# A change to a kernel

A Trainium2 kernel in raw Bass. Each change is traced through the code before it is run; then its result is given, and at the end why.

## The inputs

From the reference program:

~~~python
kernel_name = 'mk_macaron_d1_jaxref_r8_b293f8'
~~~

The reference program's inputs, by name, type and shape:

~~~text
L0_attn_x: float32 [2, 2048, 128]
L0_attn_rope_cos: float32 [508, 4]
L0_attn_rope_sin: float32 [508, 4]
L0_attn_wq: float32 [128, 128]
L0_attn_wk: float32 [128, 128]
L0_attn_wv: float32 [128, 128]
L0_attn_wo: float32 [128, 128]
L0_attn_q_norm_w: float32 [8]
L0_attn_k_norm_w: float32 [8]
L0_ffn_gate_w: float32 [8, 128]
L0_ffn_w_gate: float32 [8, 128, 176]
L0_ffn_w_up: float32 [8, 128, 176]
L0_ffn_w_down: float32 [8, 176, 128]
L0_ffn_sw_gate: float32 [128, 176]
L0_ffn_sw_up: float32 [128, 176]
L0_ffn_sw_down: float32 [176, 128]
L0_ffn_shared_gate_w: float32 [1, 128]
~~~

## The kernel

This version passes the check below. Parts that the changes do not touch are left out, as marked.

~~~python
from contextlib import ExitStack
import concourse.bass as bass
from concourse import mybir
F32 = mybir.dt.float32
F32R = mybir.dt.float32r
BF16 = mybir.dt.bfloat16
ALU = mybir.AluOpType
ACT = mybir.ActivationFunctionType
AX = mybir.AxisListType
P = 128
D = 128
BATCH, SEQ = 2, 2048
T = BATCH * SEQ
NT = T // P
BLK = 512
NB = T // BLK
TPB = BLK // P
BPS = SEQ // BLK
E = 8
I = 176
R = (E + 1) * I
CH = -(-R // P)
TAIL = R - (CH - 1) * P
TAIL_UP = P // 2
assert 0 < TAIL <= TAIL_UP and E * I <= (CH - 1) * P
HEADS, HD = 16, 8
HD1 = HD + 1
BH = BATCH * HEADS
PATCH = 508
KT = SEQ // P
LN_EPS, RMS_EPS = 1e-5, 1e-6
# ... lines 32 to 37 stand in the diff
KR = len(PAIRS) * HD
MR = 3
MROW = KR
KS = KR + MR
HALF = P // 2
assert KS <= HALF
HI, LO = 0, 1
PASSES = [(HI, HI), (HI, LO), (LO, HI)]
def flat(a):
    return a[:] if len(a.shape) == 2 else a[:].rearrange("p c d -> p (c d)")
def prime(eng, *sems):
    for s in sems:
        eng.sem_inc(s, PRIME)
def build(nc, x_in, rope_cos, rope_sin, wq, wk, wv, wo, q_norm_w, k_norm_w, gate_w, w_gate, w_up,
# ... lines 52 to 54 left out
    out_dram = out.rearrange("b (n p) d -> p (b n) d", p=P)
    q_rows = nc.dram_tensor("q_rows", (BH, HD, 3, SEQ), BF16).ap()
    k_rows = nc.dram_tensor("k_rows", (BH, HD, 3, SEQ), BF16).ap()
    sum_rows = nc.dram_tensor("sum_rows", (BH, HD1, SEQ), F32).ap()
    comb_rows = [nc.dram_tensor("comb_rows" + tag, (E + 1, T), F32).ap() for tag in ("1", "3")]
    nc.disable_value_cache = True
    with ExitStack() as ctx:
        def sb(name, shape, dt=F32):
            return ctx.enter_context(nc.sbuf_tensor(name, shape, dt))
        def sem(name):
            return ctx.enter_context(nc.semaphore(name))
        ps = ctx.enter_context(nc.psum_tensor("ps", [P, 8, BLK], F32))
        x = sb("x", [P, NT, D])
        stats = sb("stats", [P, NT, 6])
# ... lines 69 to 75 stand in the diff
        head_mean = sb("head_mean", [P, HEADS])
        swap = sb("swap", [P, P])
        rank = sb("rank", [P, E])
        gateT = [sb("gateT" + part, [P, P], F32R) for part in ("_hi", "_lo")]
        wqT = [sb("wqT" + part, [P, D], F32R) for part in ("_hi", "_lo")]
        wkT = [sb("wkT" + part, [P, D], F32R) for part in ("_hi", "_lo")]
        wvT = [sb("wvT" + part, [P, D], F32R) for part in ("_hi", "_lo")]
        woT = sb("woT", [P, D])
        norm_w = sb("norm_w", [P, 2])
        rope = sb("rope", [P, 2, BLK])
        logits = sb("logits", [P, NT, E + 1])
        v = sb("v", [P, BATCH, HEADS, KT, HD])
        combT = v[0:E + 1].rearrange("p b h t d -> p (b h t d)")
        q_head = [sb(f"q_head{i}", [P, SEQ], BF16) for i in range(BUFS)]
        k_head = [sb(f"k_head{i}", [P, SEQ], BF16) for i in range(BUFS)]
# ... lines 91 to 106 stand in the diff
        qk_stored = [sem(f"qk_stored{i}") for i in range(2)]
        qkv_phase(nc, sem, ps, xnT, (wqT, wkT, wvT), norm_w, head_mean, swap, rope, ident, v,
                  q_rows, k_rows, q_head, k_head, qk_loaded, qk_stored)
        with ExitStack() as sums_ctx:
            def kept(name, shape, dt=F32):
                return sums_ctx.enter_context(nc.sbuf_tensor("at_" + name, shape, dt))
            sums_stored = sem("sums_stored")
            o_loaded = [sem(f"o_loaded{b}") for b in range(BATCH)]
            o = kept("o", [P, BPS, BLK])
            den = kept("den", [P, BLK])
            inv = kept("inv", [P, BLK])
            late = Late(sem, kept, ps, x, stats, xnT, ident, gateT, logits, rank, combT, comb_rows[1], woT,
                        block_rows, sum_rows, o, den, inv, o_loaded)
# ... lines 120 to 126 stand in the diff
    consts = sem("ld_consts")
    filled = sem("ld_filled")
    turned = sem("ld_turned")
    copied = sem("ld_copied")
    lows = sem("ld_lows")
    with ExitStack() as tmp:
        def tb(name, shape, dt=F32):
            return tmp.enter_context(nc.sbuf_tensor(name, shape, dt))
        raw = tb("ld_raw", [P, 4, D])
# ... lines 136 to 144 left out
        def _(sp):
            sp.dma_start(ident[:], g["c_ident"]).then_inc(consts, 16)
            for i, w in enumerate(("wq", "wk", "wv", "wo")):
                sp.dma_start(raw[:, i, :], g[w]).then_inc(consts, 16)
# ... lines 149 to 160 left out
            w_loaded, loaded = g["w_loaded"], g["loaded"]
            for i, (routed, shared) in enumerate((("w_gate", "sw_gate"), ("w_up", "sw_up"))):
                sp.dma_start(raw_w[i][:, 0:E * I].rearrange("h (e i) -> h e i", e=E),
                               g[routed].rearrange("e h i -> h e i")).then_inc(w_loaded[i], 16)
                sp.dma_start(raw_w[i][:, E * I:R], g[shared]).then_inc(w_loaded[i], 16)
            tail_up = (CH - 1) * P + TAIL_UP
# ... lines 167 to 173 stand in the diff
            sp.dma_start(down[0:I - P, full + 1, :], g["sw_down"][P:I, :]).then_inc(w_loaded[2], 16)
            sp.dma_start(g["block_rows"][:], g["c_block_rows"]).then_inc(loaded, 16)
            sp.dma_start(g["head_mean"][:], g["c_head_mean"]).then_inc(loaded, 16)
            sp.dma_start(g["swap"][:], g["c_swap"]).then_inc(loaded, 16)
            sp.dma_start(g["rank"][:], g["c_rank"]).then_inc(loaded, 16)
            sp.wait_ge(consts, 16 * 15)
# ... lines 180 to 190 left out
        def _(pe):
            pe.wait_ge(consts, 16 * 15)
            for i in range(4):
                pe.transpose(ps[:, i, 0:D], raw[:, i, :], ident[:]).then_inc(turned, 1)
            pe.transpose(ps[:, 4, 0:E + 1], raw_gate[:], ident[0:E + 1, 0:E + 1]).then_inc(turned, 1)
            pe.matmul(ps[:, 5, 0:2], dim_rows[:], raw_nw[:], start=True, stop=True).then_inc(turned, 1)
            for i in range(2):
                for n in range(TPB):
                    last = pe.transpose(ps[0:HD // 2, 6 + i, n * P:(n + 1) * P], raw_rope[:, i, n, :], ident[:])
                last.then_inc(turned, 1)
            pe.wait_ge(lows, 4)
            for i in range(2):
                pe.wait_ge(copied, 7 + i)
                pe.matmul(ps[:, i, :], pair_rows[:, i, :], ropeT[:, i, :], start=True, stop=True).then_inc(turned, 1)
        @block.vector
        def _(dve):
# ... lines 207 to 221 left out
            dve.wait_ge(turned, 6)
# ... lines 223 to 240 left out
def norm_phase(nc, sem, tag, ps, x, stats, xnT, ident, gateT=None, logits=None,
               weights=(), late=None):
# ... lines 243 to 246 left out
    turned = sem(tag + "_turned")
    rounded = sem(tag + "_rounded")
# ... lines 249 to 252 left out
    kept = sem(tag + "_kept")
    TURNED, SCORED, BACK, BANKS = 0, 3, 5, 3
    NE = E + 1
    with ExitStack() as tmp:
        def tb(name, shape):
            return tmp.enter_context(nc.sbuf_tensor(f"{tag}_{name}", shape, F32))
# ... lines 259 to 267 left out
        xn = tb("xn", [P, 2, TPB, D])
# ... lines 269 to 271 left out
        def _(dve):
# ... lines 273 to 285 left out
            def low(b):
                dve.wait_ge(rounded, b + 1)
                cols = slice(b * BLK, (b + 1) * BLK)
                dve.tensor_tensor(xnT[LO][:, cols], ps[:, TURNED + b % BANKS, :], xnT[HI][:, cols].bitcast(F32),
                                  ALU.subtract).then_inc(rest, 1)
            for b in range(NB):
                if b >= 2:
                    dve.wait_ge(turned, b - 1)
# ... lines 294 to 302 left out
        def _(pe):
            def route(b):
                pe.wait_ge(rest, b + 1)
                if b >= 2:
                    pe.wait_ge(scored_kept, b - 1)
                for n, (wp, xp) in enumerate(PASSES):
                    last = pe.matmul(ps[:, SCORED + b % 2, :], gateT[wp][:], xnT[xp][:, b * BLK:(b + 1) * BLK],
                                     start=(n == 0), stop=(n == len(PASSES) - 1))
                last.then_inc(scored, 1)
            def turn_back(b):
                pe.wait_ge(scored_kept, b + 1)
                if b >= 2:
                    pe.wait_ge(kept, b - 1)
                for j in range(TPB):
                    last = pe.transpose(ps[:, BACK + b % 2, j * NE:(j + 1) * NE], scoresT[:, b % 2, j * P:(j + 1) * P],
                                        ident[0:NE, 0:NE])
                last.then_inc(back, 1)
            for b in range(NB + 4):
                if b < NB:
# ... lines 322 to 326 left out
                    last.then_inc(turned, 1)
# ... lines 328 to 332 left out
        def _(act):
            act.wait_ge(step, 7)
            act.activation(std[:], var[:], ACT.Sqrt).then_inc(rooted, 1)
            for b in range(NB + 4):
                if b < NB:
                    act.wait_ge(turned, b + 1)
                    act.activation(xnT[HI][:, b * BLK:(b + 1) * BLK], ps[:, TURNED + b % BANKS, :], ACT.Copy).then_inc(rounded, 1)
                if gateT is not None and 2 <= b < NB + 2:
                    n = b - 2
                    act.wait_ge(scored, n + 1)
# ... lines 343 to 350 stand in the diff
                    n = b - 4
                    act.wait_ge(back, n + 1)
                    act.activation(logits[:, n * TPB:(n + 1) * TPB, :],
                                   ps[:, BACK + n % 2, 0:TPB * NE].rearrange("p (n e) -> p n e", e=NE),
                                   ACT.Copy).then_inc(kept, 1)
        @block.gpsimd
        def _(pool):
            for i, (raw, parts, _, _) in enumerate(weights):
                pool.wait_ge(w_rounded, i + 1)
                for c in range(0, CH * P, W_PIECE):
                    cols = slice(c, c + W_PIECE)
# ... lines 362 to 368 left out
def routing_phase(nc, sem, tag, ps, logits, rank, ident, combT, comb_rows, comb_stored):
# ... lines 370 to 373 left out
    turned = sem(tag + "_turned")
    kept = [sem(f"{tag}_kept{i}") for i in range(2)]
    NE = E + 1
    BANKS = 4
    with ExitStack() as tmp:
        def tb(name, shape, dt=F32):
            return tmp.enter_context(nc.sbuf_tensor(f"{tag}_{name}", shape, dt))
# ... lines 381 to 384 left out
        first = tb("first", [P, NT, E])
# ... lines 386 to 393 left out
        def _(dve):
# ... lines 395 to 401 left out
            dve.tensor_tensor(ex[:], lg, wide(top[:, 0, :]), ALU.subtract).then_inc(shifted, 1)
# ... lines 403 to 424 left out
            for b in range(1, NB, 2):
                dve.wait_ge(turned, b + 1)
                dve.tensor_copy(combT[:, b * BLK:(b + 1) * BLK],
                                ps[0:NE, b % BANKS, :]).then_inc(kept[1], 1)
        @block.scalar
        def _(act):
# ... lines 431 to 433 left out
            for b in range(0, NB, 2):
                act.wait_ge(turned, b + 1)
                act.activation(combT[:, b * BLK:(b + 1) * BLK],
                               ps[0:NE, b % BANKS, :], ACT.Copy).then_inc(kept[0], 1)
        @block.tensor
        def _(pe):
            pe.wait_ge(split, 1)
            for b in range(NB):
                if b >= BANKS:
                    pe.wait_ge(kept[b % 2], (b - BANKS) // 2 + 1)
                for j in range(TPB):
                    last = pe.transpose(ps[0:NE, b % BANKS, j * P:(j + 1) * P], comb[:, b * TPB + j, :], ident[:])
                last.then_inc(turned, 1)
        @block.sync
        def _(sp):
            for n in range(NB // 2):
                cols = slice(2 * n * BLK, 2 * (n + 1) * BLK)
# ... lines 451 to 470 stand in the diff
        cuts = [0] + [r for r in range(1, rows[c]) if (c * P + r) % I == 0] + [rows[c]]
        pieces.append([(a, b, (c * P + a) // I) for a, b in zip(cuts, cuts[1:])])
    def cw_count(n):
        return 16 * sum(len(pieces[m % CH]) for m in range(n % CW, n + 1, CW))
    with ExitStack() as tmp:
        def tb(name, shape, dt=F32):
            return tmp.enter_context(nc.sbuf_tensor(f"{tag}_{name}", shape, dt))
# ... lines 478 to 607 stand in the diff
                blk, c = divmod(n, CH)
                for a, b, expert in pieces[c]:
                    row = comb_rows[expert:expert + 1, blk * BLK:(blk + 1) * BLK]
                    sp.dma_start(cw[a:b, n % CW, :], row.broadcast_to([b - a, BLK])).then_inc(cw_loaded[n % CW], 16)
            def store(blk):
                sp.wait_ge(added, blk + 1 + PRIME)
                sp.dma_start(out_dram[:, blk * TPB:(blk + 1) * TPB, :],
                             x[:, blk * TPB:(blk + 1) * TPB, :]).then_inc(stored, 16)
# ... lines 616 to 625 stand in the diff
                    beside.store_comb(sp, 1)
                    sp.wait_ge(comb_stored, 16 * 2)
                load(n)
                if out_dram is not None and n >= 2 * CH - 1 and n % CH == CH - 1:
                    store(n // CH - 1)
            if out_dram is not None:
                store(NB - 1)
            if out_dram is not None:
                sp.wait_ge(stored, 16 * NB)
def qkv_phase(nc, sem, ps, xnT, weights, norm_w, head_mean, swap, rope, ident, v, q_rows, k_rows,
# ... lines 636 to 657 left out
    ORDER = turned_blocks + [n for n in range(NB) if n not in turned_blocks]
# ... lines 659 to 665 left out
    with ExitStack() as tmp:
        def tb(name, shape, dt=F32):
            return tmp.enter_context(nc.sbuf_tensor("qk_" + name, shape, dt))
# ... lines 669 to 675 left out
        parts = tb("parts", [P, 2, 2, 3, BLK], BF16)
        block = tmp.enter_context(nc.Block())
        @block.tensor
        def _(pe):
            def project(m):
                cols = ORDER[m] * BLK
                for i in range(2):
                    if m >= 2:
                        pe.wait_ge(normed, 2 * (m - 2) + i + 1)
                    for n, (wp, xp) in enumerate(PASSES):
                        last = pe.matmul(ps[:, QK + 2 * (m % 2) + i, :], weights[i][wp][:], xnT[xp][:, cols:cols + BLK],
                                         start=(n == 0), stop=(n == len(PASSES) - 1))
                    last.then_inc(projected, 1)
            def project_v(m):
                if m >= 1:
                    pe.wait_ge(v_kept, m)
                for j in range(TPB):
                    tokens = slice(ORDER[m] * BLK + j * P, ORDER[m] * BLK + (j + 1) * P)
# ... lines 694 to 697 left out
            def mean(m):
                if m >= 1:
                    pe.wait_ge(rooted, m)
                for i in range(2):
                    pe.wait_ge(squared, 2 * m + i + 1)
                    for j in range(TPB):
                        at = (i * TPB + j) * HEADS
# ... lines 705 to 775 left out
        def _(dve):
            def split(m):
                par = m % 2
# ... lines 779 to 786 left out
            for m in range(NB):
                par = m % 2
# ... lines 789 to 834 left out
def load_head(sp, q, k, q_rows, k_rows, loaded):
    for base in (HALF, 0):
        for part in range(3):
            first = PAIRS.index((part, 0))
            times = 3 - part
            rows = slice(base + first * HD, base + (first + times) * HD)
# ... lines 841 to 843 left out
SUM_DMAS = BPS
ROWS_OF_BATCH = HEADS * BPS
def load_sums(sp, b, sum_rows, o, den, loaded):
    heads = sum_rows[b * HEADS:(b + 1) * HEADS]
    sp.dma_start(den[b * ROWS_OF_BATCH:(b + 1) * ROWS_OF_BATCH, :],
                 heads[:, HD, :].rearrange("h (n t) -> h n t", n=BPS)).then_inc(loaded, 16)
    for n in range(BPS):
        sp.dma_start(o[:, n, :], heads[:, 0:HD, n * BLK:(n + 1) * BLK]).then_inc(loaded, 16)
def attention_phase(nc, sem, kept, ps, v, identb, q, k, vals, q_rows, k_rows, qk_loaded, qk_stored,
# ... lines 853 to 857 left out
    AHEAD, LAG = 2, 9
    TURNS = BH - AHEAD
    SRING = 3
    MRING = 2
    VSTEPS = 4
# ... lines 863 to 881 left out
    def entry(h, g, c, last=False):
        return 1 + h * ENTRIES + g * CHUNKS + c + (1 if g > TURN_MAXIMA and not last else 0)
    def bank(i, g, c, last=False):
# ... lines 885 to 887 left out
    with ExitStack() as tmp:
# ... lines 889 to 895 left out
        prob = tmp.enter_context(nc.sbuf_tensor("at_prob", [P, PROBS, CHUNKS, BLK], F32))
        block = tmp.enter_context(nc.Block())
        S, M, O = 0, SRING, SRING + 2 * MRING
        @block.gpsimd
        def _(pool):
# ... lines 901 to 903 left out
            def split(h, i):
                at = h * VSTEPS
# ... lines 906 to 935 left out
        def _(sp):
# ... lines 937 to 944 left out
            def turn(h, i):
                place_maxima(h + 1, (i + 1) % BUFS)
                sp.wait_ge(weighed, (h + 1) * KT + PRIME)
                load_head(sp, q[i], k[i], q_rows[h + BUFS], k_rows[h + BUFS], qk_loaded[i])
                store_sums(h)
# ... lines 950 to 970 left out
        def _(act):
# ... lines 972 to 986 left out
            def turn(h, i, last=False):
# ... lines 988 to 1006 left out
        def _(pe):
            def maxima(h, i, j):
# ... lines 1009 to 1011 left out
                at = M + 2 * (j // 2 % MRING) + j % 2
# ... lines 1013 to 1028 left out
            def weigh(h, i, g, half, last=False):
# ... lines 1030 to 1039 left out
            def turn(h, i, loads=None, last=False):
# ... lines 1041 to 1082 left out
        def _(dve):
            def reduce(h, i, j):
                dve.wait_ge(max_scored, h * PAIRS_OF_HEAD + j + 1)
                at = M + 2 * (j % MRING)
                dve.tensor_reduce(mx[i][:, j // 2, j % 2:j % 2 + 1], ps[:, at:at + 2, :].rearrange("p a t -> p (a t)"),
                                  AX.X, ALU.max).then_inc(max_reduced, 1)
            def turn(h, i, last=False):
                for j in range(2, PAIRS_OF_HEAD):
                    reduce(h, i, j)
                if not last:
                    for j in range(2):
                        reduce(h + 1, (i + 1) % BUFS, j)
                dve.wait_ge(max_reduced, (h + 1) * PAIRS_OF_HEAD)
                if not (isinstance(h, int) and h < BUFS):
                    dve.wait_ge(max_split, (h - BUFS + 1) * VSTEPS)
                dve.tensor_reduce(neg[i][:], mx[i][:], AX.X, ALU.max, negate=True).then_inc(max_found, 1)
# ... lines 1099 to 1107 left out
            dve.wait_ge(values_placed, BH)
# ... lines 1109 to 1112 left out
class Late:
    def __init__(self, sem, kept, ps, x, stats, xnT, ident, gateT, logits, rank, combT, comb_rows, woT,
                 block_rows, sum_rows, o, den, inv, o_loaded):
        self.ps, self.x, self.stats, self.xnT, self.ident = ps, x, stats, xnT, ident
        self.gateT, self.logits, self.rank, self.combT, self.comb_rows = gateT, logits, rank, combT, comb_rows
# ... lines 1118 to 1123 left out
        self.added = sem("lt_added")
# ... lines 1125 to 1127 left out
        self.turned = sem("lt_turned")
        self.high = sem("lt_high")
        self.low = sem("lt_low")
# ... lines 1131 to 1133 left out
        self.logits_kept = sem("lt_logits_kept")
        self.chained = sem("lt_chained")
        self.shifted = sem("lt_shifted")
        self.exped = sem("lt_exped")
        self.split = sem("lt_split")
        self.comb_turned = sem("lt_comb_turned")
        self.comb_kept = sem("lt_comb_kept")
        self.comb_stored = sem("lt_comb_stored")
# ... lines 1142 to 1148 stand in the diff
        self.top = kept("top", [P, 6, NH])
        self.comb = kept("comb", [P, NH, E + 1])
        self.count = 0
    def tiles(self, b):
        return slice(b * NT // BATCH, (b + 1) * NT // BATCH)
    def load_sums(self, sp, b):
        load_sums(sp, b, self.sum_rows, self.o, self.den, self.o_loaded[b])
    def invert(self, dve, b):
        rows = rows_of(b * BPS)
        dve.wait_ge(self.o_loaded[b], 16 * (1 + BPS))
        dve.reciprocal(self.inv[rows, :], self.den[rows, :]).then_inc(self.inverted, 1)
    def spread_out(self, pe, blk, bank, ring):
        pe.wait_ge(self.inverted, blk // BPS + 1)
        if blk >= ring:
            pe.wait_ge(self.divided, blk - ring + 1)
        pe.matmul(self.ps[:, bank, :], self.block_rows[rows_of(blk), blk, :], self.inv[rows_of(blk), :],
                  start=True, stop=True).then_inc(self.spread, 1)
    def divide(self, dve, blk, bank):
        dve.wait_ge(self.spread, blk + 1)
        if blk >= 2:
            dve.wait_ge(self.projected, blk - 1)
        dve.tensor_tensor(self.oT[:, blk % 2, :], self.o[:, blk % BPS, :], self.ps[:, bank, :],
                          ALU.mult).then_inc(self.divided, 1)
    def project(self, pe, blk, bank, ring):
        pe.wait_ge(self.divided, blk + 1)
        if blk >= ring:
            pe.wait_ge(self.added, blk - ring + 1)
        for j in range(TPB):
            last = pe.matmul(self.ps[:, bank, j * D:(j + 1) * D], self.oT[:, blk % 2, j * P:(j + 1) * P], self.woT[:],
                             start=True, stop=True)
        last.then_inc(self.projected, 1)
    def add(self, dve, blk, bank):
        dve.wait_ge(self.projected, blk + 1)
        tiles = self.x[:, blk * TPB:(blk + 1) * TPB, :].rearrange("p n d -> p (n d)")
        dve.tensor_tensor(tiles, self.ps[:, bank, :], tiles, ALU.add).then_inc(self.added, 1)
        dve.wait_ge(self.added, blk + 1)
        for j in range(blk * TPB, (blk + 1) * TPB):
            last = dve.bn_stats(self.stats[:, j, :], self.x[:, j, :])
        last.then_inc(self.step, 1)
    def vary(self, dve, b):
# ... lines 1189 to 1191 left out
        at = b * (BPS + 7) + BPS
        dve.wait_ge(self.step, at)
        dve.tensor_tensor(total, even[:, :, 1], odd[:, :, 1], ALU.add).then_inc(self.step, 1)
        dve.tensor_tensor(diff, even[:, :, 1], odd[:, :, 1], ALU.subtract).then_inc(self.step, 1)
        dve.tensor_tensor(within, even[:, :, 2], odd[:, :, 2], ALU.add).then_inc(self.step, 1)
        dve.wait_ge(self.step, at + 3)
        dve.scalar_tensor_tensor(between, diff, 0.25, diff, ALU.mult, ALU.mult).then_inc(self.step, 1)
        dve.tensor_scalar(spread, within, 1.0 / D, LN_EPS, ALU.mult, ALU.add).then_inc(self.step, 1)
# ... lines 1200 to 1209 left out
    def normalize(self, dve, blk):
        if blk >= 2:
            dve.wait_ge(self.turned, blk - 1)
        for j in range(TPB):
            n = blk * TPB + j
            last = dve.tensor_scalar(self.xn[:, blk % 2, j, :], self.x[:, n, :], self.small[:, 3, n:n + 1],
                                     self.small[:, 8, n:n + 1], ALU.subtract, ALU.mult)
        last.then_inc(self.normed, 1)
    def turn(self, pe, blk, bank, ring):
        pe.wait_ge(self.normed, blk + 1)
        if blk >= ring:
            pe.wait_ge(self.logits_kept, blk - ring + 1)
        for j in range(TPB):
            last = pe.transpose(self.ps[:, bank, j * P:(j + 1) * P], self.xn[:, blk % 2, j, :], self.ident[:])
        last.then_inc(self.turned, 1)
    def keep_high(self, act, blk, bank):
        act.wait_ge(self.turned, blk + 1)
        act.activation(self.xnT[HI][:, blk * BLK:(blk + 1) * BLK], self.ps[:, bank, :], ACT.Copy).then_inc(self.high, 1)
    def keep_low(self, dve, blk, bank):
        cols = slice(blk * BLK, (blk + 1) * BLK)
        dve.wait_ge(self.high, blk + 1)
        dve.tensor_tensor(self.xnT[LO][:, cols], self.ps[:, bank, :], self.xnT[HI][:, cols].bitcast(F32),
                          ALU.subtract).then_inc(self.low, 1)
    def score(self, pe, blk, bank):
        pe.wait_ge(self.low, blk + 1)
        for n, (wp, xp) in enumerate(PASSES):
            last = pe.matmul(self.ps[:, bank, :], self.gateT[wp][:], self.xnT[xp][:, blk * BLK:(blk + 1) * BLK],
                             start=(n == 0), stop=(n == len(PASSES) - 1))
        last.then_inc(self.scored, 1)
    def keep_scores(self, act, blk, bank):
        act.wait_ge(self.scored, blk + 1)
        if blk >= 1:
            act.wait_ge(self.back, blk)
        act.activation(self.scoresT[:], self.ps[0:E + 1, bank, :], ACT.Copy).then_inc(self.scored_kept, 1)
    def turn_back(self, pe, blk, bank):
        NE = E + 1
        pe.wait_ge(self.scored_kept, blk + 1)
        for j in range(TPB):
            last = pe.transpose(self.ps[:, bank, j * NE:(j + 1) * NE], self.scoresT[:, j * P:(j + 1) * P],
                                self.ident[0:NE, 0:NE])
        last.then_inc(self.back, 1)
    def keep_logits(self, act, blk, bank):
        NE = E + 1
        act.wait_ge(self.back, blk + 1)
        act.activation(self.logits[:, blk * TPB:(blk + 1) * TPB, :],
                       self.ps[:, bank, 0:TPB * NE].rearrange("p (n e) -> p n e", e=NE), ACT.Copy).then_inc(self.logits_kept, 1)
# ... lines 1256 to 1265 left out
    def route(self, dve, b, stage):
        NE, NH = E + 1, NT // BATCH
        ex, prob, key, first, both, rest = [self.wide[:, i, :, :] for i in range(6)]
# ... lines 1269 to 1306 left out
    def turn_comb(self, pe, blk, bank, ring):
        pe.wait_ge(self.split, blk // BPS + 1)
        if blk >= ring:
            pe.wait_ge(self.comb_kept, blk - ring + 1)
        for j in range(TPB):
            last = pe.transpose(self.ps[0:E + 1, bank, j * P:(j + 1) * P], self.comb[:, blk % BPS * TPB + j, :], self.ident[:])
        last.then_inc(self.comb_turned, 1)
    def keep_comb(self, dve, blk, bank):
        dve.wait_ge(self.comb_turned, blk + 1)
        dve.tensor_copy(self.combT[:, blk * BLK:(blk + 1) * BLK], self.ps[0:E + 1, bank, :]).then_inc(self.comb_kept, 1)
    def store_comb(self, sp, b):
        cols = slice(b * SEQ, (b + 1) * SEQ)
        sp.wait_ge(self.comb_kept, (b + 1) * BPS)
        sp.dma_start(self.comb_rows[:, cols], self.combT[:, cols]).then_inc(self.comb_stored, 16)
    def tail_pe(self, pe, at, M):
        if at in (4, 5, 7, 9):
            blk = (4, 5, 7, 9).index(at)
            self.spread_out(pe, blk, M + blk % 2, 2)
        if at in (6, 8, 10, 12):
            blk = (6, 8, 10, 12).index(at)
            self.project(pe, blk, M + 2 + blk % 2, 2)
        if 19 <= at < 19 + BPS:
            self.turn(pe, at - 19, M + at - 19, BPS)
        if 22 <= at < 22 + BPS:
# ... lines 1331 to 1338 stand in the diff
        if 20 <= at < 20 + BPS:
            self.keep_high(act, at - 20, M + at - 20)
        if 23 <= at < 23 + BPS:
            self.keep_scores(act, at - 23, M + at - 23)
        if 25 <= at < 25 + BPS:
            self.keep_logits(act, at - 25, M + at - 25)
# ... lines 1345 to 1347 left out
    def tail_dve(self, dve, M):
        self.invert(dve, 0)
        for blk in range(BPS + 1):
# ... lines 1351 to 1356 left out
        for blk in range(BPS):
            self.normalize(dve, blk)
            if blk >= 1:
                self.keep_low(dve, blk - 1, M + blk - 1)
        self.keep_low(dve, BPS - 1, M + BPS - 1)
        for stage in range(6):
# ... lines 1363 to 1418 stand in the diff
        "L0_ffn_shared_gate_w"]
def _constants():
    import numpy as np
    row = np.arange(P)
    col = np.arange(CH * P)
    expert = np.tile(np.arange(E + 1), 3)
# ... lines 1425 to 1456 left out
~~~

## The check

Each version is built for the chip and then run in the instruction-level simulator with its race detector on. The run must end, and the outputs must be finite and agree with the reference within bounds. A version can fail by a data race, a semaphore race, a deadlock, NaN or inf, wrong values, a read of memory that it has not written, or a refusal by the build. The simulator fills memory that was never written with NaN and refuses most reads of bytes that still belong to an earlier tile.

## Change 1, to the kernel above

~~~diff
--- before.py
+++ after.py
@@ -32,6 +32,7 @@
 BUFS = 3
 PROBS = 4
 W_DMAS = (3, 2, 3)
+W_AFTER = (1, 2, 5)
 PRIME = 1
 W_PIECE = 208
 PAIRS = [(0, 0), (0, 1), (0, 2), (1, 0), (1, 1), (2, 0)]
@@ -69,7 +70,7 @@
         xnT = [sb("xnT" + part, [P, T], F32R) for part in ("_hi", "_lo")]
         wgate = [sb("wgate" + part, [P, CH * P], F32R) for part in ("_hi", "_lo")]
         wup = [sb("wup" + part, [P, CH * P], F32R) for part in ("_hi", "_lo")]
-        wdown = sb("wdown", [P, CH, D])
+        wdown = [sb("wdown" + part, [P, CH, D], F32R) for part in ("_hi", "_lo")]
         ident = sb("ident", [P, P])
         identb = sb("identb", [P, P], BF16)
         block_rows = sb("block_rows", [P, NB, P])
@@ -91,16 +92,16 @@
         vals = [sb(f"vals{i}", [P, KT, 32]) for i in range(BUFS)]
         with ExitStack() as weights_ctx:
             raw_w = [weights_ctx.enter_context(nc.sbuf_tensor("raw_" + w, [P, CH * P], F32))
-                     for w in ("wgate", "wup")] + [flat(wdown)]
+                     for w in ("wgate", "wup", "wdown")]
             w_loaded = [sem("ld_" + w) for w in ("wgate", "wup", "wdown")]
             loaded = sem("ld_loaded")
             load_phase(nc, sem, sb, locals())
             norm_phase(nc, sem, "n1", ps, x, stats, xnT, ident, gateT, logits,
-                       weights=list(zip(raw_w, (wgate, wup), w_loaded, W_DMAS)),
-                       late=((loaded, 16 * 4), (w_loaded[2], 16 * W_DMAS[2])))
+                       weights=list(zip(raw_w, (wgate, wup, wdown), w_loaded, W_DMAS)),
+                       late=((loaded, 16 * 4),))
         comb_stored = sem("r1_comb_stored")
         routing_phase(nc, sem, "r1", ps, logits, rank, ident, combT, comb_rows[0], comb_stored)
-        expert_phase(nc, sem, "e1", ps, x, xnT, wgate, wup, wdown, comb_rows[0], comb_stored, ident,
+        expert_phase(nc, sem, "e1", ps, x, xnT, wgate, wup, wdown, comb_rows[0], comb_stored, ident, q_head,
                      stats=stats)
         norm_phase(nc, sem, "n2", ps, x, stats, xnT, ident)
         qk_loaded = [sem(f"qk_loaded{i}") for i in range(BUFS)]
@@ -120,7 +121,7 @@
             attention_phase(nc, sem, kept, ps, v, identb, q_head, k_head, vals, q_rows, k_rows, qk_loaded,
                             qk_stored, sum_rows, sums_stored, late)
             expert_phase(nc, sem, "e3", ps, x, xnT, wgate, wup, wdown, comb_rows[1], late.comb_stored, ident,
-                         out_dram=out_dram, beside=late, sums_stored=sums_stored)
+                         q_head, out_dram=out_dram, beside=late, sums_stored=sums_stored)
 def load_phase(nc, sem, sb, g):
     ps, ident, raw_w = g["ps"], g["ident"], g["raw_w"]
     x_loaded = [sem(f"ld_x_loaded{i}") for i in range(4)]
@@ -167,7 +168,7 @@
             sp.dma_start(raw_w[0][:, tail_up:tail_up + TAIL], g["sw_up"][:, I - TAIL:I]).then_inc(w_loaded[0], 16)
             full = E * I // P
             assert full * P == E * I and (CH - full - 1) * P < I <= (CH - full) * P
-            down = raw_w[2].rearrange("p (c d) -> p c d", c=CH)
+            down = raw_w[2][:].rearrange("p (c d) -> p c d", c=CH)
             sp.dma_start(down[:, 0:full, :],
                            g["w_down"].rearrange("e i h -> (e i) h").rearrange("(c p) h -> p c h", p=P)).then_inc(w_loaded[2], 16)
             sp.dma_start(down[:, full, :], g["sw_down"][0:P, :]).then_inc(w_loaded[2], 16)
@@ -343,8 +344,8 @@
                     if n >= 2:
                         act.wait_ge(back, n - 1)
                     act.activation(scoresT[:, n % 2, :], ps[0:NE, SCORED + n % 2, :], ACT.Copy).then_inc(scored_kept, 1)
-                if 1 <= b < 1 + len(weights):
-                    raw, parts, arrived, dmas = weights[b - 1]
+                if len(weights) and b in W_AFTER:
+                    raw, parts, arrived, dmas = weights[W_AFTER.index(b)]
                     act.wait_ge(arrived, 16 * dmas)
                     act.activation(flat(parts[HI]), raw[:], ACT.Copy).then_inc(w_rounded, 1)
                 if gateT is not None and b >= 4:
@@ -451,20 +452,22 @@
                 for i in range(2):
                     sp.wait_ge(kept[i], n + 1)
                 sp.dma_start(comb_rows[:, cols], combT[:, cols]).then_inc(comb_stored, 16)
-def expert_phase(nc, sem, tag, ps, x, xnT, wgate, wup, wdown, comb_rows, comb_stored, ident, stats=None,
+def expert_phase(nc, sem, tag, ps, x, xnT, wgate, wup, wdown, comb_rows, comb_stored, ident, room, stats=None,
                  out_dram=None, beside=None, sums_stored=None):
     gated = sem(tag + "_gated")
     upped = sem(tag + "_upped")
     silued = sem(tag + "_silued")
     weighted = sem(tag + "_weighted")
     downed = sem(tag + "_downed")
+    product = sem(tag + "_product")
+    rounded = sem(tag + "_rounded")
     hidden_ready = sem(tag + "_hidden_ready")
     summed_kept = sem(tag + "_summed_kept")
     turned = sem(tag + "_turned")
     added = sem(tag + "_added")
     stored = sem(tag + "_stored")
     rows = [P] * (CH - 1) + [TAIL]
-    CW = 8
+    CW, HIDDENS, DOWN_AFTER = 8, BUFS, 3
     cw_loaded = [sem(f"{tag}_cw_loaded{c}") for c in range(CW)]
     pieces = []
     for c in range(CH):
@@ -478,130 +481,129 @@
         cw = tb("cw", [P, CW, BLK])
         silu = tb("silu", [P, 2, BLK])
         part = tb("part", [P, 2, BLK])
-        hidden = tb("hidden", [P, 2, BLK])
+        hidden = [[room[i][:, m * SEQ // 2:(m + 1) * SEQ // 2].bitcast(F32R) for i in range(HIDDENS)] for m in (HI, LO)]
         yT = tb("yT", [P, BLK])
         block = tmp.enter_context(nc.Block())
-        GATE, UP, SIDE, Y, YT = 0, 2, 4, 6, 7
-        def over_blocks(first, turn):
-            first()
-            for blk in range(NB):
-                turn(blk, blk % 2, blk == NB - 1)
+        GATE, UP, Y, YT = 0, 2, 6, 7
+        UPS = 4 if beside is None else 3
+        SIDE = (UP + 3, YT)
+        N = NB * CH
         @block.tensor
         def _(pe):
-            def up(blk, par, c):
-                n, i, cols = blk * CH + c, (par + c) % 2, slice(c * P, (c + 1) * P)
-                tokens = bass.ds(blk * BLK, BLK)
-                if not (isinstance(n, int) and n < 2):
-                    pe.wait_ge(hidden_ready, n - 1)
-                for bank, w, done in ((GATE, wgate, gated), (UP, wup, upped))[:1 if c == CH - 1 else 2]:
-                    for m, (wp, xp) in enumerate(PASSES):
-                        last = pe.matmul(ps[:, bank + i, :], w[wp][:, cols], xnT[xp][:, tokens],
-                                         start=(m == 0), stop=(m == len(PASSES) - 1))
-                    last.then_inc(done, 1)
-            def down(blk, par, c):
-                pe.wait_ge(hidden_ready, blk * CH + c + 1)
+            def up(n):
+                blk, c = divmod(n, CH)
+                cols, tokens = slice(c * P, (c + 1) * P), slice(blk * BLK, (blk + 1) * BLK)
+                if n >= 2:
+                    pe.wait_ge(product if (n - 2) % CH == CH - 1 else silued, n - 1)
+                for m, (wp, xp) in enumerate(PASSES):
+                    last = pe.matmul(ps[:, GATE + n % 2, :], wgate[wp][:, cols], xnT[xp][:, tokens],
+                                     start=(m == 0), stop=(m == len(PASSES) - 1))
+                last.then_inc(gated, 1)
+                if c == CH - 1:
+                    return
+                if n >= UPS:
+                    pe.wait_ge(hidden_ready, n - UPS + 1)
+                for m, (wp, xp) in enumerate(PASSES):
+                    last = pe.matmul(ps[:, UP + n % UPS, :], wup[wp][:, cols], xnT[xp][:, tokens],
+                                     start=(m == 0), stop=(m == len(PASSES) - 1))
+                last.then_inc(upped, 1)
+            def down(n):
+                blk, c = divmod(n, CH)
+                pe.wait_ge(hidden_ready, n + 1)
                 if c == 0:
                     pe.wait_ge(summed_kept, blk + PRIME)
-                pe.matmul(ps[:, Y, :], wdown[0:rows[c], c, :], hidden[0:rows[c], (par + c) % 2, :],
-                          start=(c == 0), stop=(c == CH - 1)).then_inc(downed, 1)
-            def first():
-                for c in range(3):
-                    up(0, 0, c)
-                down(0, 0, 0)
-            def turn(blk, par, last):
-                for c in range(3, CH + 3):
-                    if c < CH:
-                        up(blk, par, c)
-                    elif not last:
-                        up(blk + 1, 1 - par, c - CH)
-                    if c - 2 < CH:
-                        down(blk, par, c - 2)
-                    elif not last:
-                        down(blk + 1, 1 - par, c - 2 - CH)
+                for m, (wp, hp) in enumerate(PASSES):
+                    last = pe.matmul(ps[:, Y, :], wdown[wp][0:rows[c], c, :], hidden[hp][n % HIDDENS][0:rows[c], :],
+                                     start=(c == 0 and m == 0), stop=(c == CH - 1 and m == len(PASSES) - 1))
+                last.then_inc(downed, 1)
+            for s in range(N + DOWN_AFTER + 1):
+                if s < N:
+                    up(s)
+                if DOWN_AFTER <= s < N + DOWN_AFTER:
+                    down(s - DOWN_AFTER)
+                if beside is not None:
+                    beside.beside_pe(pe, s, SIDE)
+                blk, c = divmod(s - DOWN_AFTER - 1, CH)
+                if c == CH - 1 and blk >= 0:
+                    pe.wait_ge(summed_kept, blk + 1 + PRIME)
+                    pe.wait_ge(added, blk + PRIME)
                     if beside is not None:
-                        beside.beside_pe(pe, blk * CH + c, SIDE)
-                pe.wait_ge(summed_kept, blk + 1 + PRIME)
-                pe.wait_ge(added, blk + PRIME)
-                for j in range(TPB):
-                    tr = pe.transpose(ps[:, YT, j * P:(j + 1) * P], yT[:, j * P:(j + 1) * P], ident[:])
-                tr.then_inc(turned, 1)
-            over_blocks(first, turn)
+                        beside.leave_bank(pe, blk)
+                    for j in range(TPB):
+                        tr = pe.transpose(ps[:, YT, j * P:(j + 1) * P], yT[:, j * P:(j + 1) * P], ident[:])
+                    tr.then_inc(turned, 1)
         @block.scalar
         def _(act):
-            def gate(blk, par, c):
-                n, i = blk * CH + c, (par + c) % 2
+            def gate(n):
+                r = rows[n % CH]
                 act.wait_ge(gated, n + 1)
-                if not (isinstance(n, int) and n < 2):
+                if n >= 2:
                     act.wait_ge(weighted, n - 1)
-                act.activation(silu[0:rows[c], i, :], ps[0:rows[c], GATE + i, :], ACT.Silu).then_inc(silued, 1)
+                act.activation(silu[0:r, n % 2, :], ps[0:r, GATE + n % 2, :], ACT.Silu).then_inc(silued, 1)
+            def high(n):
+                r = rows[n % CH]
+                act.wait_ge(product, n + 1)
+                if n >= HIDDENS:
+                    act.wait_ge(downed, n - HIDDENS + 1)
+                act.activation(hidden[HI][n % HIDDENS][0:r, :], ps[0:r, UP + n % UPS, :], ACT.Copy).then_inc(rounded, 1)
+            prime(act, summed_kept)
+            for s in range(N + DOWN_AFTER):
+                if s < N:
+                    gate(s)
                 if beside is not None:
-                    beside.beside_act(act, n, SIDE)
-            def first():
-                gate(0, 0, 0)
-                gate(0, 0, 1)
-            def turn(blk, par, last):
-                for c in range(2, CH + 2):
-                    if c < CH:
-                        gate(blk, par, c)
-                    elif not last:
-                        gate(blk + 1, 1 - par, c - CH)
-                act.wait_ge(downed, (blk + 1) * CH)
-                act.activation(yT[:], ps[:, Y, :], ACT.Copy).then_inc(summed_kept, 1)
-            prime(act, summed_kept)
-            over_blocks(first, turn)
+                    beside.beside_act(act, s, SIDE)
+                if 1 <= s < N + 1:
+                    high(s - 1)
+                blk, c = divmod(s - DOWN_AFTER, CH)
+                if c == CH - 1 and blk >= 0:
+                    act.wait_ge(downed, (blk + 1) * CH)
+                    act.activation(yT[:], ps[:, Y, :], ACT.Copy).then_inc(summed_kept, 1)
         @block.gpsimd
         def _(pool):
-            def weigh(blk, par, c):
-                n, i = blk * CH + c, (par + c) % 2
+            for n in range(N):
+                r = rows[n % CH]
                 pool.wait_ge(silued, n + 1)
                 pool.wait_ge(cw_loaded[n % CW], cw_count(n))
-                if not (isinstance(n, int) and n < 2):
-                    pool.wait_ge(hidden_ready, n - 1)
-                pool.tensor_tensor(part[0:rows[c], i, :], silu[0:rows[c], i, :], cw[0:rows[c], n % CW, :],
+                if n >= 2:
+                    pool.wait_ge(product, n - 1)
+                pool.tensor_tensor(part[0:r, n % 2, :], silu[0:r, n % 2, :], cw[0:r, n % CW, :],
                                    ALU.mult).then_inc(weighted, 1)
-            for c in range(CH):
-                weigh(0, 0, c)
-            for c in range(CH):
-                weigh(1, 1, c)
-            for it in range(1, NB // 2):
-                for par in range(2):
-                    for c in range(CH):
-                        weigh(it * 2 + par, par, c)
         @block.vector
         def _(dve):
-            def multiply(blk, par, c):
-                n, i = blk * CH + c, (par + c) % 2
+            def multiply(n):
+                blk, c = divmod(n, CH)
                 dve.wait_ge(weighted, n + 1)
-                up = ps[TAIL_UP:TAIL_UP + TAIL, GATE + i, :]
+                up = ps[TAIL_UP:TAIL_UP + TAIL, GATE + n % 2, :]
                 if c < CH - 1:
                     dve.wait_ge(upped, blk * (CH - 1) + c + 1)
-                    up = ps[:, UP + i, :]
-                if not (isinstance(n, int) and n < 2):
-                    dve.wait_ge(downed, n - 1)
-                dve.tensor_tensor(hidden[0:rows[c], i, :], part[0:rows[c], i, :], up, ALU.mult).then_inc(hidden_ready, 1)
+                    up = ps[:, UP + n % UPS, :]
+                else:
+                    dve.wait_ge(hidden_ready, n - UPS + 1)
+                dve.tensor_tensor(ps[0:rows[c], UP + n % UPS, :], part[0:rows[c], n % 2, :], up,
+                                  ALU.mult).then_inc(product, 1)
+            def low(n):
+                r = rows[n % CH]
+                dve.wait_ge(rounded, n + 1)
+                dve.tensor_tensor(hidden[LO][n % HIDDENS][0:r, :], ps[0:r, UP + n % UPS, :],
+                                  hidden[HI][n % HIDDENS][0:r, :].bitcast(F32), ALU.subtract).then_inc(hidden_ready, 1)
+            prime(dve, added)
+            for s in range(N + DOWN_AFTER + 1 + TPB):
+                if s < N:
+                    multiply(s)
+                if 1 <= s < N + 1:
+                    low(s - 1)
+                blk, c = divmod(s - DOWN_AFTER - 1, CH)
+                if c == CH - 1 and 0 <= blk < NB:
+                    dve.wait_ge(turned, blk + 1)
+                    tiles = x[:, blk * TPB:(blk + 1) * TPB, :].rearrange("p n d -> p (n d)")
+                    dve.scalar_tensor_tensor(tiles, ps[:, YT, :], 0.5, tiles, ALU.mult, ALU.add).then_inc(added, 1)
+                blk, j = divmod(s - DOWN_AFTER - 1 - CH, CH)
+                if stats is not None and j < TPB and blk >= 0:
+                    if j == 0:
+                        dve.wait_ge(added, blk + 1 + PRIME)
+                    dve.bn_stats(stats[:, blk * TPB + j, :], x[:, blk * TPB + j, :])
                 if beside is not None:
-                    beside.beside_dve(dve, n, SIDE)
-            def first():
-                for c in range(3 + TPB):
-                    multiply(0, 0, c)
-            def turn(blk, par, last):
-                for c in range(3 + TPB, CH + 3):
-                    if c < CH:
-                        multiply(blk, par, c)
-                    elif not last:
-                        multiply(blk + 1, 1 - par, c - CH)
-                dve.wait_ge(turned, blk + 1)
-                tiles = x[:, bass.ds(blk * TPB, TPB), :].rearrange("p n d -> p (n d)")
-                dve.scalar_tensor_tensor(tiles, ps[:, YT, :], 0.5, tiles, ALU.mult, ALU.add).then_inc(added, 1)
-                for j in range(TPB):
-                    if not last:
-                        multiply(blk + 1, 1 - par, 3 + j)
-                    if stats is not None:
-                        dve.wait_ge(added, blk + 1 + PRIME)
-                        dve.bn_stats(stats[:, bass.ds(blk * TPB + j, 1), :].rearrange("p n s -> p (n s)"),
-                                     x[:, bass.ds(blk * TPB + j, 1), :].rearrange("p n d -> p (n d)"))
-            prime(dve, added)
-            over_blocks(first, turn)
+                    beside.beside_dve(dve, s, SIDE)
         @block.sync
         def _(sp):
             def load(n):
@@ -616,10 +618,11 @@
             if beside is None:
                 sp.wait_ge(comb_stored, 16 * (NB // 2))
             else:
-                sp.wait_ge(sums_stored, 16 * SUM_DMAS * BH + PRIME)
-                beside.load_sums(sp, 1)
                 sp.wait_ge(comb_stored, 16)
             for n in range(NB * CH):
+                if beside is not None and n == 3:
+                    sp.wait_ge(sums_stored, 16 * SUM_DMAS * BH + PRIME)
+                    beside.load_sums(sp, 1)
                 if n >= CW:
                     sp.wait_ge(weighted, n - CW + 1)
                 if beside is not None and n == BPS * CH:
@@ -1142,7 +1145,7 @@
         NH = NT // BATCH
         self.oT = kept("oT", [P, 2, BLK])
         self.small = kept("small", [P, 9, NT])
-        self.xn = kept("xn", [P, 2, TPB, D])
+        self.xn = self.oT[:].rearrange("p i (t d) -> p i t d", d=D)
         self.scoresT = kept("scoresT", [E + 1, BLK])
         self.ex9 = kept("ex9", [P, NH, 1])
         self.wide = kept("wide", [P, 6, NH, E])
@@ -1331,8 +1334,8 @@
             self.score(pe, at - 22, M + at - 22)
         if 24 <= at < 24 + BPS:
             self.turn_back(pe, at - 24, M + at - 24)
-        if 41 <= at < 41 + BPS:
-            self.turn_comb(pe, at - 41, M + at - 41, BPS)
+        if 37 <= at < 37 + BPS:
+            self.turn_comb(pe, at - 37, M + at - 37, BPS)
     def tail_act(self, act, at, M):
         if at == 16:
             self.root(act, 0)
@@ -1363,56 +1366,66 @@
             self.route(dve, 0, stage)
         for blk in range(BPS):
             self.keep_comb(dve, blk, M + blk)
+    TURNS = (19, 21, 26, 31)
+    def leave_bank(self, pe, blk):
+        if blk == 0:
+            pe.wait_ge(self.added, NB)
+        elif blk < 3:
+            pe.wait_ge(self.logits_kept, BPS + 2 * blk)
+        elif blk == 3:
+            pe.wait_ge(self.comb_kept, NB)
     def beside_pe(self, pe, n, S):
         for i in range(BPS):
             blk = BPS + i
             if n == 6 + 2 * i:
-                self.spread_out(pe, blk, S, 1)
+                self.spread_out(pe, blk, S[0], 1)
             if n == 8 + 2 * i:
-                self.project(pe, blk, S + 1, 1)
-            if n == 20 + 3 * i:
-                self.turn(pe, blk, S + i % 2, 2)
-            if n == 23 + 3 * i:
-                self.score(pe, blk, S + i % 2)
-            if n == 25 + 3 * i:
-                self.turn_back(pe, blk, S + i % 2)
-            if n == 43 + i:
-                self.turn_comb(pe, blk, S + i % 2, 2)
+                self.project(pe, blk, S[1], 1)
+            if n == self.TURNS[i]:
+                self.turn(pe, blk, S[i % 2], 2)
+            if n == self.TURNS[i] + 3:
+                self.score(pe, blk, S[i % 2])
+            if n == self.TURNS[i] + 5:
+                self.turn_back(pe, blk, S[i % 2])
+            if n == 45 + i:
+                self.turn_comb(pe, blk, S[i % 2], 2)
     def beside_act(self, act, n, S):
         if n == 17:
             self.root(act, 1)
         for i in range(BPS):
             blk = BPS + i
-            if n == 21 + 3 * i:
-                self.keep_high(act, blk, S + i % 2)
-            if n == 24 + 3 * i:
-                self.keep_scores(act, blk, S + i % 2)
-            if n == 26 + 3 * i:
-                self.keep_logits(act, blk, S + i % 2)
-        if n == 37:
+            if n == self.TURNS[i] + 1:
+                self.keep_high(act, blk, S[i % 2])
+            if n == self.TURNS[i] + 4:
+                self.keep_scores(act, blk, S[i % 2])
+            if n == self.TURNS[i] + 6:
+                self.keep_logits(act, blk, S[i % 2])
+        if n == 39:
             self.exps_shared(act, 1)
             self.exps(act, 1)
     def beside_dve(self, dve, n, S):
-        if n == 3:
+        if n == 4:
             self.invert(dve, 1)
-        for i in range(BPS):
-            blk = BPS + i
-            if n == 6 + 2 * i:
-                self.divide(dve, blk, S)
-            if n == 8 + 2 * i:
-                self.add(dve, blk, S + 1)
-            if n == 18 + 3 * i:
-                self.normalize(dve, blk)
-            if n == 21 + 3 * i:
-                self.keep_low(dve, blk, S + i % 2)
-            if n == 43 + i:
-                self.keep_comb(dve, blk, S + i % 2)
         if n == 15:
             self.vary(dve, 1)
         if n == 17:
             self.invert_root(dve, 1)
-        if 36 <= n < 42:
-            self.route(dve, 1, n - 36)
+        for i in range(BPS):
+            blk = BPS + i
+            if n == 6 + 2 * i:
+                self.divide(dve, blk, S[0])
+            if n == 8 + 2 * i:
+                self.add(dve, blk, S[1])
+            if n == self.TURNS[i] - 2:
+                self.normalize(dve, blk)
+            if n == self.TURNS[i] + 1:
+                self.keep_low(dve, blk, S[i % 2])
+            if n == 45 + i:
+                self.keep_comb(dve, blk, S[i % 2])
+        if n == 37:
+            self.route(dve, 1, 0)
+        if 39 <= n < 44:
+            self.route(dve, 1, n - 38)
 _INS = ["L0_attn_x", "L0_attn_rope_cos", "L0_attn_rope_sin", "L0_attn_wq", "L0_attn_wk", "L0_attn_wv",
         "L0_attn_wo", "L0_attn_q_norm_w", "L0_attn_k_norm_w", "L0_ffn_gate_w", "L0_ffn_w_gate",
         "L0_ffn_w_up", "L0_ffn_w_down", "L0_ffn_sw_gate", "L0_ffn_sw_up", "L0_ffn_sw_down",
~~~

### Trace

1. Hunks in order.
   - `W_AFTER = (1, 2, 5)` is added.
   - `wdown` becomes two F32R tensors `[P, 13, 128]`.
   - `raw_w` gains a real `raw_wdown` `[P, 1664]`. It joins `weights` in `norm_phase`, and `late` shrinks.
   - `expert_phase` takes `q_head` as `room`.
   - `down` is taken from `raw_w[2][:]`.
   - The ACT rounding moves to trips 1, 2 and 5.
   - `expert_phase` is rewritten. GATE is banks 0-1, UP has 4 banks (3 with `beside`), SIDE is (5, 7), Y is 6 and YT is 7. New semaphores are `product` and `rounded`, and `hidden` lies in `q_head`.
   - `load_sums` moves to SP trip 3.
   - `self.xn` aliases `oT`.
   - `turn_comb` in the tail moves from 41 to 37.
   - `leave_bank`, `TURNS` and the side schedule are new.

2. Constants: R = 1584, CH = 13, TAIL = 48, TAIL_UP = 64, NB = 8, N = 104, TPB = BPS = 4.

3. `room[i][:, m*1024:(m+1)*1024].bitcast(F32R)` is 2048 bytes, so 512 words. Two halves fill one 4096-byte `q_head`. In e1 the heads are not yet loaded, and e3 follows attention. The fit closes.

4. GATE ring: `up(n)` waits `silued >= n-1`, or `product >= n-1` after a tail. At n = 14 the predecessor is 12, whose up rows 64:112 lie in the GATE bank, so `product >= 13` covers the DVE read. Closed.

5. UP ring: `up(n)` waits `hidden_ready >= n-UPS+1`, which is `low(n-UPS)`. At the tail, n = 12, PE writes no UP bank. DVE writes `ps[0:48, UP+n%UPS]` itself after `dve.wait_ge(hidden_ready, n - UPS + 1)`. The product has one PSUM input, an SBUF `part` and a 4-byte PSUM output, which the Trainium skill's PSUM page allows. Closed.

6. Hidden ring of 3: `high(n)` waits `downed >= n-2`, and `low(n)` waits `rounded >= n+1`, so both halves are free. PE at step s runs `down(s-3)`, which needs `low(s-3)`, done in DVE step s-2. `high(s-3)` needs `down(s-6)`, issued at PE step s-3. There is no cycle.

7. Block end: for blk 0, `down(12)` is in PE step 15, ACT keeps Y at step 15, and PE turns at step 16 after `summed_kept >= 2`. DVE adds at 16. `down(13)`, also in step 16, waits `summed_kept >= 2`. For blk 7 the steps are ACT 106, PE 107 and DVE 107, with stats at 108-111. The ranges end at 106, 107 and 111, so all fit.

8. Bank 7 with `beside`: projections are at 8, 10, 12 and 14, and the adds at the same steps. YT at 16 waits `self.added >= 8`. `turn(5)` at 21 waits normed 6, made at DVE step 19, after the YT read at 16. YT at 29 waits `logits_kept >= 6` (ACT 27). `turn(7)` at 31 follows `normalize(7)` at DVE 29, whose beside part comes after the YT add. YT at 42 waits `logits_kept >= 8` (ACT 37). Combs are at 46 and 48, and YT at 55 waits `comb_kept >= 8`. Closed.

9. Bank 5: spreads run at 6..12, turns at 19 and 26, and combs at 45 and 47. `turn(6)` waits `logits_kept >= 5`, made at ACT 25. `up` has only banks 2-4 here. Closed.

10. Does the `xn` alias meet `oT` live? `normalize(4)` at DVE 17 writes half 0. The last reader is `project(6)`, whose `projected` DVE waited on in `add(6)` at 12. `project(7)` was waited on at 14, before `normalize(5)` at 19. In the tail, the printed `project` precedes each `add`. Closed as far as printed.

11. Is there a cycle through ACT's beside work? `high(s-1)` follows `beside_act(s)`, so ACT must not wait on DVE beside work of step s. `root` at 17 needs `vary` at 15. `keep_high` needs only PE. `exps` at 39 needs `shifted`; route stage 0 is at 37 and stage 1 at 39. Which stage increments `shifted` is left out. Likewise the tail `exps` position against `turn_comb` at 37 is left out. Both remain open and are not guessed at.

12. SP: `load_sums` at n = 3 waits only on attention's stores. `invert(1)` at DVE 4 waits for it. Closed.

13. Now who writes each byte of `raw_wdown`? full = 11. The printed DMAs write `down[:, 0:11, :]`, `down[:, 11, :]` and `down[0:I - P, full + 1, :]`, which is `down[0:48, 12, :]`. That matches `W_DMAS[2] = 3`. Partitions 48..127 of columns 1536..1663 get no printed write.

14. Who reads them? Formerly only `wdown[0:rows[c], c, :]`, 48 rows at c = 12, so the gap was harmless. Now `act.activation(flat(parts[HI]), raw[:], ACT.Copy)` reads all 128 partitions and all 1664 columns at trip b = 5. The pool loop also walks all columns in pieces of 208. The wait `16 * dmas` = 48 covers only the three DMAs.

15. Could a fill cover it? `raw_wgate` also has columns without a DMA (1584..1599, 1648..1663), and `raw_wup` has 1584..1663. A fill for those two probably stands in left-out lines, where `ld_filled` is used. For the third tensor no fill was needed before, as it was `flat(wdown)` with only 48 tail rows read. The diff adds none. A generic fill over all of `raw_w` is possible but not printed.

16. The later matmul still reads `wdown[wp][0:48, 12, :]`, so the final values would not carry the gap. The fault is the whole-tile read itself, of fresh memory holding NaN.

17. Space: `wdown` grows by 6656 bytes, while `xn` and `hidden` give back 4096 each in their own phases. Attention therefore grows by 2560 bytes, but its total cannot be formed from the printed lines.

18. Ranking: the first fault met would be the ACT copy of `raw_wdown` in n1, reading partitions 48..127 of the last chunk with no visible writer. It is certain on every schedule unless an unseen fill covers the third tensor. The expert ring and the side banks trace clean, and the open order questions of step 11 come later. The forecast is a read of never-written memory, with real doubt because of the left-out fill.

Verdict before the run: it reads memory that it has not written, or goes out of bounds (chance of passing: 45 in 100).

### Result

The version passed the check. It also gave the right result on a Trainium2 chip.

## Why change 1 passed

A near version failed with a data race:

~~~text
RaceCondition: Single-core race (core 0)
WRITE(ps) without proper synchronization with prior op READ(ps) which is DVE instruction #1729, but this WRITE is only synchronized with DVE instructions through #1728.
Prior Instruction I-28162 : DVE TensorTensor wait:S[e3_rounded]>=23 out=[dt.float32r@q_head1_set+512:[[1024, 128], [1, 512]]] in=[dt.float32@ps_set+1536:[[4096, 128], [1, 512]], dt.float32@q_head1_set:[[1024, 128], [1, 512]]] op=AluOpType.subtract  update:S[e3_hidden_ready]++1
[cut]
~~~

From that version to this one:

~~~diff
--- before.py
+++ after.py
@@ -578,4 +578,6 @@
                     dve.wait_ge(upped, blk * (CH - 1) + c + 1)
                     up = ps[:, UP + n % UPS, :]
+                else:
+                    dve.wait_ge(hidden_ready, n - UPS + 1)
                 dve.tensor_tensor(ps[0:rows[c], UP + n % UPS, :], part[0:rows[c], n % 2, :], up,
                                   ALU.mult).then_inc(product, 1)
~~~

The delicate place is the tail chunk. PE writes no UP bank there, so DVE writes its product straight into `ps[0:rows[c], UP + n % UPS, :]`, and no `upped` wait covers the bank. `dve.wait_ge(hidden_ready, n - UPS + 1)` keeps it right.

The near version lacks that line. In e3 `UPS` is 3. The prior op waits `e3_rounded>=23`, so it is `low(22)`. It reads ps at 1536, bank 3 (2 + 22 % 3), and writes `q_head1` (22 % 3 = 1). The write is likely `multiply(25)`, chunk 12 of block 1, also bank 3.

Its `weighted` wait reaches back through Pool's `pool.wait_ge(product, n - 1)`, so product >= 24, which is `multiply(23)`. DVE issues that just before `low(22)`: likely #1728 beside #1729. The added wait is `hidden_ready >= 23`, exactly `low(22)`.

In e1, with `UPS` 4, the same chain covers the reader: at n = 12 it reaches `multiply(10)`, issued after `low(8)`. As the message shows, the checker wants a wait or an explicit drain even between a DVE read and a later DVE write of the same bytes. Whether the missing wait would harm a chip was not run.

The whole-tile read of `raw_wdown` did no harm in the run. What wrote its remaining rows is not visible.

The trace in hindsight. Steps 16 and 18 went wrong. Step 14 counted the reads correctly: `act.activation(flat(parts[HI]), raw[:], ACT.Copy)` does take rows 48 to 127 of chunk 12, which no printed DMA writes. Step 18 then ranked this first, as certain unless something unseen filled the tensor, although step 15 had already met the counter-evidence. The passing kernel rounds `raw_wgate` and `raw_wup` whole too, with columns that no printed DMA writes, and `ld_filled` is declared. So something unprinted, probably a fill, writes raw weights, and its reach was assumed to stop at two tensors. The printed code left that open and gave no ground for calling the read a fault.

Step 5 closed the tail write by quoting the right wait, but never asked what else orders it. Counting `product >= 24` against `low(22)` would have shown that in e3 nothing printed does. The bank and ring counts of steps 4 and 6 to 10 hold on recount.

To carry over. When an engine starts writing its result into a PSUM ring slot that another engine usually fills, find the wait that covers the slot's last reader, even one on the same engine, and recount it for each ring depth: a chain that suffices with four banks can stop one instruction short with three.
